# A change to a kernel

A Trainium2 kernel in raw Bass. Each change is traced through the code before it is run; then its result is given, and at the end why.

## The inputs

The reference program's inputs, by name, type and shape:

~~~text
L0_attn_x: float32 [2, 1024, 256]
L0_attn_Wq: float32 [256, 256]
L0_attn_Wk: float32 [256, 256]
L0_attn_Wv: float32 [256, 256]
L0_attn_Wp: float32 [256, 256]
L0_attn_bp: float32 [256]
L0_ffn_W_fc: float32 [1024, 256]
L0_ffn_W_proj: float32 [256, 1024]
L1_attn_wq_a: float32 [192, 256]
L1_attn_q_a_ln_w: float32 [192]
L1_attn_wq_b: float32 [3072, 192]
L1_attn_wkv_a: float32 [128, 256]
L1_attn_kv_a_ln_w: float32 [64]
L1_attn_wkv_b: float32 [4096, 64]
L1_attn_wo: float32 [256, 2048]
L1_ffn_w1: float32 [704, 256]
L1_ffn_w2: float32 [704, 256]
L1_ffn_w3: float32 [256, 704]
~~~

## The kernel

This version passes the check below. Parts that the changes do not touch are left out, as marked.

~~~python
import concourse.bass as bass
from concourse import mybir
from contextlib import ExitStack
F32 = mybir.dt.float32
F32R = mybir.dt.float32r
BF16 = mybir.dt.bfloat16
ALU = mybir.AluOpType
ACT = mybir.ActivationFunctionType
AX = mybir.AxisListType
P = 128
B, T, E = 2, 1024, 256
NT = T // P
KE = E // P
HALF = 512
# ... lines 15 to 22 left out
TOK_B = TOK_G // 2
# ... lines 24 to 29 left out
QL, KL = 192, 64
# ... lines 31 to 43 left out
class Phase:
# ... lines 45 to 48 left out
    def sem(self, name):
        s = self.ctx.enter_context(self.nc.semaphore(f"{self.tag}_{name}"))
        self.sems.append(s)
        return s
    def part(self, tag):
# ... lines 54 to 108 left out
def act_high(e, banks, units, turned, high):
    for u, (srcs, hi, _) in enumerate(units):
        e.wait_ge(turned, u + 1)
        m, n = srcs[0].shape[-1], srcs[0].shape[0] * len(srcs)
        e.activation(hi, banks[u % len(banks)][0:m, 0:n], ACT.Copy).then_inc(high, 1)
def dve_low(e, banks, units, high, low):
    for u, (srcs, hi, lo) in enumerate(units):
# ... lines 116 to 119 left out
        e.tensor_tensor(lo, banks[u % len(banks)][0:m, 0:n], hi[0:m].bitcast(F32), ALU.subtract).then_inc(low, 1)
# ... lines 121 to 155 left out
def weights0(nc, C, W, Wq, Wk, Wv, Wp, Wfc, Wproj):
    with Phase(nc, "w0") as ph:
# ... lines 158 to 198 left out
        with nc.Block() as block:
# ... lines 200 to 214 left out
            def _(e):
                link = chained(e, step)
                def ternary(src, dst, came, made):
# ... lines 218 to 226 left out
                    link(e.tensor_tensor(pos[:, :, :], pos[:, :, :], neg[:, :, :], ALU.subtract))
# ... lines 228 to 237 left out
def layer_norm_engines(ph, C, x, came, xn, xt_h, xt_l, banks):
# ... lines 239 to 247 left out
    def dve(e, link):
# ... lines 249 to 259 left out
        for tt in range(NT):
            e.tensor_scalar(xn[:, tt, :], x[:, tt, :], mv[:, tt, 0:1], rstd[:, tt:tt + 1],
                            ALU.subtract, ALU.mult).then_inc(S["xn_ready"], 1)
# ... lines 263 to 270 left out
def project0(ph, C, W, b, x_in, xt_h, xt_l, x, qk_d, v_d, bias, bp):
# ... lines 272 to 286 left out
    def sync(e):
# ... lines 288 to 291 left out
        for mt in range(4):
# ... lines 293 to 295 left out
            for part, stage in ((0, stage_h), (1, stage_l)):
                e.dma_start(qk_d[part, mt * P:(mt + 1) * P, bass.ds(b * T, T)], stage[:, mt, :].bitcast(F32)).then_inc(stored, 16)
# ... lines 298 to 310 left out
    def project_tensor(e, n):
# ... lines 312 to 317 left out
        if kind == "qk":
            m, t = slice(mt * P, (mt + 1) * P), slice(c * HALF, (c + 1) * HALF)
            ins = accumulate(e, bank[:, :], three_products(
                [(W.qk_h[:, k, m], W.qk_l[:, k, m], xt_h[:, k, t], xt_l[:, k, t]) for k in range(KE)]))
        else:
            for i in range(2):
                t = slice((2 * c + i) * P, (2 * c + i + 1) * P)
# ... lines 325 to 327 left out
    def project_scalar(e, n):
        kind, mt, c = jobs[n]
        e.wait_ge(product, n + 1)
        if kind == "qk":
            e.activation(stage_h[:, mt, c * HALF:(c + 1) * HALF], banks[n % 2][:, :], ACT.Copy,
                         scale=factor(mt)).then_inc(high, 1)
        else:
            e.activation(stage_v[:, c, :], banks[n % 2][:, :], ACT.Copy).then_inc(high, 1)
    def project_vector(e, n):
        kind, mt, c = jobs[n]
        if kind == "qk":
            e.wait_ge(high, n + 1)
            at = slice(c * HALF, (c + 1) * HALF)
            e.scalar_tensor_tensor(out=stage_l[:, mt, at], in0=banks[n % 2][:, :], scalar=factor(mt),
                                   in1=stage_h[:, mt, at].bitcast(F32), op0=ALU.mult,
                                   op1=ALU.subtract).then_inc(low, 1)
# ... lines 344 to 349 left out
def feed0(ph, C, W, before, b, xt_h, xt_l, x, bias, acc_d):
# ... lines 351 to 359 left out
        ph.sem(n) for n in ("up", "relu", "squared", "high", "low", "fourth", "joined"))
    down, sums, root, step, biased, added, out = (
        ph.sem(n) for n in ("down", "sums", "root", "step", "biased", "added", "out"))
# ... lines 363 to 366 left out
    def tensor(e):
        def lift(n):
# ... lines 369 to 371 left out
            t = slice(c * HALF, (c + 1) * HALF)
# ... lines 373 to 375 left out
        def drop(c):
# ... lines 377 to 379 left out
            for i in range(4):
                tt = 4 * c + i
                q = slice(i * P, (i + 1) * P)
# ... lines 383 to 389 left out
                e.matmul(ssq[:, tt:tt + 1], total[:, c, i * P:(i + 1) * P], C.ones[:, 0:1],
                         start=True, stop=True).then_inc(sums, 1)
        for n in range(len(jobs)):
            if n < before.jobs:
                before.project_tensor(e, n)
            lift(n)
            if n == before.jobs:
                drop(0)
        drop(NCH - 1)
    def scalar(e):
        def round_h(n):
            c, m = jobs[n]
            e.wait_ge(squared, n + 1)
            e.activation(h_h[:, c, m, :], h[:, n % RING, :], ACT.Copy).then_inc(high, 1)
            if n >= RING:
                e.wait_ge(joined, n - RING + 1)
            e.activation(sq[:, n % RING, :], h[:, n % RING, :], ACT.Square).then_inc(fourth, 1)
        for n, (c, m) in enumerate(jobs):
            if n < before.jobs:
                before.project_scalar(e, n)
            e.wait_ge(up, n + 1)
            if n >= RING:
                e.wait_ge(squared, n - RING + 1)
            e.activation(r[:, n % RING, :], up_banks[n % 2][:, :], ACT.Relu).then_inc(relu, 1)
            if n >= 2:
                round_h(n - 2)
        for n in range(len(jobs) - 2, len(jobs)):
            round_h(n)
        e.wait_ge(step, 1)
        e.activation(rms[:, :], ms[:, :], ACT.Sqrt).then_inc(root, 1)
    def gpsimd(e):
        for n, (c, m) in enumerate(jobs):
            e.wait_ge(relu, n + 1)
            if n >= RING:
                e.wait_ge(high, n - RING + 1)
                e.wait_ge(low, n - RING + 1)
                e.wait_ge(fourth, n - RING + 1)
            e.tensor_tensor(h[:, n % RING, :], r[:, n % RING, :], r[:, n % RING, :], ALU.mult).then_inc(squared, 1)
    def vector(e):
        for tt in range(NT):
            e.tensor_tensor(x[:, tt, :], x[:, tt, :], bias[:, :], ALU.add).then_inc(biased, 1)
        def join(n):
            c, m = jobs[n]
            e.wait_ge(high, n + 1)
            e.tensor_tensor(h_l[:, c, m, :], h[:, n % RING, :], h_h[:, c, m, :].bitcast(F32),
                            ALU.subtract).then_inc(low, 1)
            e.wait_ge(fourth, n + 1)
            if m == 0:
                e.tensor_copy(total[:, c, :], sq[:, n % RING, :]).then_inc(joined, 1)
            else:
                e.wait_ge(joined, n)
                e.tensor_tensor(total[:, c, :], total[:, c, :], sq[:, n % RING, :], ALU.add).then_inc(joined, 1)
        for n in range(len(jobs) + 2):
            if n < before.jobs:
                before.project_vector(e, n)
            if n >= 2:
                join(n - 2)
        e.wait_ge(sums, NT)
        e.tensor_scalar(ms[:, :], ssq[:, 0:NT], 1.0 / HID0, RMS0_EPS, ALU.mult, ALU.add).then_inc(step, 1)
        e.wait_ge(root, 1)
        e.reciprocal(rms[:, :], rms[:, :]).then_inc(step, 1)
        e.wait_ge(step, 2)
        e.wait_ge(down, NT)
        e.wait_ge(biased, NT)
        for tt in range(NT):
            e.scalar_tensor_tensor(out=x[:, tt, :], in0=down_bank[tt][:, (tt % 2) * E:(tt % 2 + 1) * E],
                                   scalar=rms[:, tt:tt + 1], in1=x[:, tt, :],
                                   op0=ALU.mult, op1=ALU.add).then_inc(added, 1)
    def sync(e):
        acc = acc_d[b].rearrange("(t p) m -> p t m", p=P)
        for n in range(NT // 2):
            t = slice(2 * n, 2 * n + 2)
            e.wait_ge(added, 2 * n + 2)
            e.dma_start(acc[:, t, :], x[:, t, :]).then_inc(out, 16)
        e.wait_ge(out, 16 * (NT // 2))
    return Programs(tensor=tensor, scalar=scalar, gpsimd=gpsimd, vector=vector, sync=sync)
class Core:
    def __init__(self, heads, groups):
        self.heads, self.groups = heads, groups
        self.steps = [(c, hd, 2 * c + i) for c in range(NQC) for hd in range(heads) for i in range(2)]
# ... lines 470 to 476 stand in the diff
    def wide(self, t):
        return sum(self.steps[x % self.SG][2] >= 4 for x in range(t))
    @staticmethod
    def n_units(i):
        return (i + 4) // 4
    def unit0(self, t):
        return t // self.SG * self.UG + sum(self.units[:t % self.SG])
    def iterate(self, e, slot, tail):
        n_it = self.groups // 2
        for t in range(self.SI):
            slot(0, t, False, False)
        for n in range(1, n_it - 1):
            for t in range(self.SI):
                slot(n, t, True, False)
        for t in range(self.SI + tail):
            slot(n_it - 1, t, True, True)
def wait_place(e, core, n, t, later, ot_out):
    tt = t - core.out_lag
    if later and 0 <= tt < core.SI and (tt + 1) % core.per_chunk == 0 and core.steps[tt % core.SG][0] == 0:
        e.wait_ge(ot_out[tt // core.SG], n * 16)
class Soft:
    def __init__(self, ph, core):
        self.core = core
        self.p = ph.sb("p", [P, NPB, T])
        self.pt = ph.sb("pt", [P, 2, core.heads, NT, QC])
        self.nm = ph.sb("nm", [P, NST])
        self.part = ph.sb("part", [P, NST])
        self.halved = ph.sem("halved")
        self.l = ph.sb("l", [P, NST])
        self.rl = ph.sb("rl", [P, NST])
        self.scored = ph.sem("scored")
        self.maxed = ph.sem("maxed")
        self.exped = ph.sem("exped")
        self.recip = ph.sem("recip")
        self.gate = ph.sem("gate")
        self.normed = ph.sem("normed")
        self.turned = ph.sem("turned")
        self.ev_dve = ph.sem("ev_dve")
        self.ev_act = ph.sem("ev_act")
        self.pv = ph.sem("pv")
        self.o_out = ph.sem("o_out")
def softmax_dve(e, C, s, n, t, later):
    core = s.core
    S = n * core.SI + t
    evacuate(e, C, s, n, t, later, 0)
    if t < core.SI:
        c, hd, i = core.steps[t % core.SG]
        e.wait_ge(s.scored, S + 1)
        k = t % NST
        k0, k1 = i // 4 * HALF, (i + 1) * P
        so_far = -MASKED
        if k0:
            so_far = s.part[:, k:k + 1]
            e.tensor_reduce(so_far, C.score[t % 2][:, 0:k0], AX.X, ALU.min).then_inc(s.halved, 1)
            e.wait_ge(s.halved, n * core.wide(core.SI) + core.wide(t + 1))
        tail = C.score[t % 2][:, k0:k1]
        e.tensor_tensor_reduce(out=tail, in0=tail, in1=C.mask_a[:, HALF - (k1 - k0):HALF], scale=1.0,
                               scalar=so_far, op0=ALU.add, op1=ALU.min,
                               accum_out=s.nm[:, k:k + 1]).then_inc(s.maxed, 1)
    if (t >= 1 or later) and t - 1 < core.SI:
        k = (t - 1) % NST
        e.wait_ge(s.exped, S)
        e.reciprocal(s.rl[:, k:k + 1], s.l[:, k:k + 1]).then_inc(s.recip, 1)
def evacuate(e, C, s, n, t, later, parity):
    core = s.core
    tt = t - LAG - (1 - parity)
    if (tt < 0 and not later) or tt >= core.SI:
        return
    c, hd, i = core.steps[tt % core.SG]
    u0 = core.unit0(tt % core.SI) + (0 if tt >= 0 else -2 * core.UG)
    mine = s.ev_act if parity else s.ev_dve
    cc = tt // core.SG * NQC + c
    for w in range(core.n_units(i)):
        if (u0 + w) % 2 != parity:
            continue
        U = n * 2 * core.UG + u0 + w
        e.wait_ge(s.turned, U + 1)
        if later or cc >= 2:
            e.wait_ge(s.pv, n * 2 * NQC + cc - 1)
        k0, k1 = 4 * w, min(4 * w + 4, i + 1)
        dst = s.pt[:, c % 2, hd, k0:k1, (i % 2) * P:(i % 2 + 1) * P]
        src = C.turn[parity][:, 0:(k1 - k0) * P].rearrange("p (k q) -> p k q", q=P)
        if parity:
            e.activation(dst, src, ACT.Copy).then_inc(mine, 1)
# ... lines 561 to 567 left out
        c, hd, i = core.steps[t % core.SG]
# ... lines 569 to 579 left out
    c, hd, i = core.steps[t % core.SG]
# ... lines 581 to 585 left out
def softmax_pe(e, C, s, n, t, later, score, value, width):
# ... lines 587 to 589 left out
        c, hd, i = core.steps[t % core.SG]
# ... lines 591 to 615 left out
    for j in range(core.pieces):
        tt = t - LAG - 2 - j
        if not ((tt >= 0 or later) and tt < core.SI and (tt + 1) % core.per_chunk == 0):
# ... lines 619 to 630 left out
        each = -(-n_k // core.pieces)
# ... lines 632 to 638 left out
def softmax_out(e, C, s, n, t, later, place):
    core = s.core
    tt = t - core.out_lag
    if (tt >= 0 or later) and tt < core.SI and (tt + 1) % core.per_chunk == 0:
# ... lines 643 to 645 left out
        e.activation(place(n, g, c), C.out[(g * NQC + c) % len(C.out)][:, 0:QC], ACT.Copy).then_inc(s.o_out, 1)
# ... lines 647 to 680 left out
        which = extra(at, g, t)
# ... lines 682 to 686 left out
    which = maxima_of(M_TURN, g, t)
# ... lines 688 to 699 left out
def attend0(nc, C, qk_d, v_d, ot_d, m_d):
    with Phase(nc, "a0") as ph:
        RM = 48
        raw = [ph.sb(f"raw_{n}", [P, H0, TOK_B]) for n in "qk"]
# ... lines 704 to 706 left out
        part = ph.sb("part", [P, G0, 4])
# ... lines 708 to 743 left out
        def rows(hd):
            return slice(64 * (hd // 2), 64 * (hd // 2) + 64)
        with nc.Block() as block:
            @block.sync
            def _(e):
                def load(g):
                    wait(e, ordered, 2 * g)
                    for m, parts in ((0, (0, 1, 0)), (1, (0, 0, 1))):
                        for blk in range(2):
                            for rep, part_ in enumerate(parts):
# ... lines 754 to 756 left out
                                e.dma_start(raw[m][r0:r0 + D0, :, :], src[:, :, at:at + TOK_B]).then_inc(landed[m], 16)
# ... lines 758 to 795 left out
            def _(e):
                def reorder(g):
                    wait(e, b_scored, (g - 2) * SLOTS)
                    for m in range(2):
                        e.wait_ge(landed[m], (g + 1) * 96)
                        src = raw[m][:, :, :].rearrange("p j t -> p t j")
# ... lines 802 to 815 left out
                e.memset(raw[0][:, :, :], 0.0).then_inc(cleared, 1)
# ... lines 817 to 833 left out
            def _(e):
                def free_a(*user):
                    r = AT_A[user] - len(a_banks)
                    if r >= 0:
# ... lines 838 to 840 left out
                        elif kind == "turn":
# ... lines 842 to 928 left out
            def _(e):
                def minimum(g, k):
# ... lines 931 to 934 left out
                    if i >= 4 and w == 0:
                        e.tensor_reduce(part[:, hd, i - 4:i - 3], bank[:, 0:n], AX.X, ALU.min).then_inc(a_maxed, 1)
                        return
                    so_far = -MASKED
                    if w:
                        e.wait_ge(a_maxed, g * SLOTS + k - 1)
                        so_far = part[:, hd, i - 4:i - 3]
# ... lines 942 to 944 left out
                def cut(g, c):
# ... lines 946 to 950 left out
                    e.tensor_tensor(m_hl[:, :, 1, :, :], src, m_hl[:, :, 0, :, :].bitcast(F32), ALU.subtract).then_inc(m_cut, 1)
# ... lines 952 to 959 left out
                e.memset(raw[1][:, :, :], -1.0).then_inc(cleared, 1)
# ... lines 961 to 976 left out
            def _(e):
# ... lines 978 to 985 left out
                def maxima_out(g, c):
                    e.wait_ge(m_turned, 2 * g + c + 1)
                    wait(e, m_saved, 16 * (2 * g + c))
                    e.activation(mt[:, :], bank_b("turn", g, c)[0:32, 0:P], ACT.Copy).then_inc(m_out, 1)
                def output(g, c):
                    e.wait_ge(pv, g * KEYS_B + (4, KEYS_B)[c])
                    wait(e, normed, 2 * g + 2 * c - 1)
                    e.activation(oraw[:, c, :], pv_bank[:, :], ACT.Copy).then_inc(o_out, 1)
# ... lines 994 to 1006 left out
def output0(ph, C, w_p, b, ot_d, acc_d, before):
# ... lines 1008 to 1016 left out
    def load(e):
        heads = ot_d[b * NG:(b + 1) * NG].rearrange("g p t -> p g t")
        for n in range(NT // 2):
            t = slice(2 * n * P, (2 * n + 2) * P)
# ... lines 1021 to 1029 left out
        for sem, value in before:
# ... lines 1031 to 1044 left out
def weights1(ph, C, W, wq_a, wkv_a, w1, w2, w3):
# ... lines 1046 to 1049 left out
    part = ph.sb("part", [P, 3])
# ... lines 1051 to 1084 left out
    def tensor(e):
        for m in range(3):
            e.wait_ge(parts, m + 1)
            e.matmul(C.banks[7][:, m:m + 1], C.ones[:, :], part[:, m:m + 1], start=True, stop=True).then_inc(totals, 1)
    def vector(e):
        link = chained(e, step)
        flat = [m[:, :, :].rearrange("p a c -> p (a c)") for m in mats]
        for m in range(3):
            e.wait_ge(came[m], 32 if m < 2 else 16)
            e.tensor_reduce(part[:, m:m + 1], flat[m], AX.X, ALU.add, apply_absolute_value=True).then_inc(parts, 1)
# ... lines 1095 to 1097 left out
        for m in range(3):
            link(e.tensor_scalar(neg[:, :], flat[m], -1.0, limit[:, m:m + 1], ALU.mult, ALU.is_gt))
            link(e.tensor_scalar(flat[m], flat[m], limit[:, m:m + 1], None, ALU.is_gt))
            link(e.tensor_tensor(flat[m], flat[m], neg[:, :], ALU.subtract))
# ... lines 1102 to 1118 left out
def fuse1(ph, C, W, before, q_ln, wq_b, wkv_b, wo, wf_d):
# ... lines 1120 to 1135 left out
    half = QL - P
    sizes = (P, half)
    turn_banks = C.banks[4:8]
    def load(e):
        e.dma_start(ln[:, 0:1], q_ln[0:P].rearrange("(p a) -> p a", a=1)).then_inc(came, 16)
        e.dma_start(ln[0:half, 1:2], q_ln[P:QL].rearrange("(p a) -> p a", a=1)).then_inc(came, 16)
        heads = wq_b.rearrange("(h r) l -> r h l", r=QHEAD)
        e.dma_start(nope[:, :, :], heads[0:NOPE, :, :]).then_inc(came, 16)
        for n, (hd, odd) in enumerate(((1, 0), (1, 1), (0, 0), (0, 1))):
# ... lines 1145 to 1150 left out
    def sync(e):
        for g in range(NG1):
# ... lines 1153 to 1155 left out
            for part in range(2):
                e.dma_start(wf_d[g][half * part:half * (part + 1), 2, :], wf[0:half, g % 2, 1, part, :]).then_inc(stored[g % 2], 16)
# ... lines 1158 to 1160 left out
        for sem, value in before.psum_free:
# ... lines 1162 to 1182 left out
    def vector(e):
        e.wait_ge(came, 16 * 9)
        for g in range(NG1):
# ... lines 1186 to 1191 left out
            for k, m in enumerate(sizes):
                e.wait_ge(high, 2 * g + k + 1)
                e.tensor_tensor(wf[0:m, g % 2, k, 1, :], f[0:m, g % 2, k, :], wf[0:m, g % 2, k, 0, :].bitcast(F32),
                                ALU.subtract).then_inc(low, 1)
    def scalar(e):
        for g in range(NG1):
            if g >= 2:
                e.wait_ge(stored[g % 2], 48 * (g // 2))
            for k, m in enumerate(sizes):
                e.wait_ge(scaled, 2 * g + k + 1)
                e.activation(wf[0:m, g % 2, k, 0, :], f[0:m, g % 2, k, :], ACT.Copy).then_inc(high, 1)
        act_high(e, turn_banks, units, turned, moved)
        for g in range(NG1):
            e.wait_ge(outp, g + 1)
            e.activation(W.wof[:, g, :], C.banks[2 + g % 2][:, 0:E], ACT.Copy).then_inc(kept, 1)
    return Programs(sync=load), Programs(sync=sync, tensor=tensor, vector=vector, scalar=scalar)
def project1(ph, C, W, b, acc_d, cos, sin, kv_ln, x, xt_h, xt_l, ql_h, ql_l, keys, v):
# ... lines 1209 to 1223 left out
    half = QL - P
    vs = ph.sb("vs", [P, NT, KL])
    units = [([qn[:, tt, k * P:(k + 1) * P] for tt in range(4 * c, 4 * c + 4)],
              ql_h[:, k, c * HALF:(c + 1) * HALF], ql_l[0:m, k, c * HALF:(c + 1) * HALF])
             for k, m in ((0, P), (1, half)) for c in range(NCH)]
# ... lines 1229 to 1238 left out
    def tensor(e):
        pe_ln(e)
        e.wait_ge(xt_ready, n_xt)
        for tt in range(NT):
            if tt >= 4:
                e.wait_ge(lat_out, tt - 3)
            t = slice(tt * P, (tt + 1) * P)
            accumulate(e, banks[tt % 4][:, 0:LAT], three_products(
                [(xt_h[:, k, t], xt_l[:, k, t], W.lat_h[:, k, :], W.lat_l[:, k, :]) for k in range(KE)])).then_inc(product, 1)
    def scalar(e):
        act_ln(e)
        for tt in range(NT):
            e.wait_ge(product, tt + 1)
            e.activation(lat[:, tt, :], banks[tt % 4][:, 0:LAT], ACT.Copy).then_inc(lat_out, 1)
# ... lines 1253 to 1265 left out
    def gpsimd(e):
        link = chained(e, pool_step)
        link(e.memset(ql_l[half:P, 1, :].bitcast(F32), 0.0))
# ... lines 1269 to 1274 left out
        for k, at in ((kk[0], KL), (kk[1], 0)):
            link(e.tensor_tensor(k[:, :, at:at + R], rot[:, 0, :, :], rot[:, 1, :, :], ALU.subtract))
# ... lines 1277 to 1294 left out
        for sem, value in before.psum_free:
# ... lines 1296 to 1302 left out
def feed1(ph, C, W, before, b, xt_h, xt_l, x, acc_d):
# ... lines 1304 to 1308 left out
        ph.sem(n) for n in ("up", "gated", "hidden", "high", "low", "down", "added", "out"))
# ... lines 1310 to 1312 left out
    def tensor(e):
        for sem, value in before.psum_free:
            e.wait_ge(sem, value)
        def lift(n):
            c, m = jobs[n]
            if n >= 2:
                e.wait_ge(hidden, n - 1)
            t = slice(c * HALF, (c + 1) * HALF)
            for j in range(2):
                w = [W.w12[:, k, (j * HT1 + m) * P:(j * HT1 + m + 1) * P] for k in range(KE)]
                ins = accumulate(e, up_banks[n % 2][j][:, :],
                                 [(w[k], xt[:, k, t]) for k in range(KE) for xt in (xt_h, xt_l)])
            ins.then_inc(up, 1)
        def drop(c):
            e.wait_ge(high, (c + 1) * HT1)
            e.wait_ge(low, (c + 1) * HT1)
            for i in range(4):
                tt = 4 * c + i
                q = slice(i * P, (i + 1) * P)
                accumulate(e, down_bank[tt][:, (tt % 2) * E:(tt % 2 + 1) * E],
                           [(hh[:, m, q], W.w3[:, m, :]) for m in range(HT1) for hh in (h_h, h_l)]).then_inc(down, 1)
        for n in range(len(jobs)):
            lift(n)
            if n >= HT1 and n % HT1 == 1:
                drop(n // HT1 - 1)
        drop(NCH - 1)
    def scalar(e):
        def round_h(n):
            c, m = jobs[n]
            e.wait_ge(hidden, n + 1)
            if c:
                e.wait_ge(down, 4)
            e.activation(h_h[:, m, :], h[:, n % RING, :], ACT.Copy).then_inc(high, 1)
        for n in range(len(jobs)):
            e.wait_ge(up, n + 1)
            if n >= RING:
                e.wait_ge(hidden, n - RING + 1)
            e.activation(gate[:, n % RING, :], up_banks[n % 2][0][:, :], ACT.Sigmoid).then_inc(gated, 1)
            if n >= 1:
                round_h(n - 1)
        round_h(len(jobs) - 1)
    def vector(e):
        def rest_h(n):
            c, m = jobs[n]
            e.wait_ge(high, n + 1)
            if c:
                e.wait_ge(down, 4)
            e.tensor_tensor(h_l[:, m, :], h[:, n % RING, :], h_h[:, m, :].bitcast(F32), ALU.subtract).then_inc(low, 1)
        for n in range(len(jobs)):
            e.wait_ge(gated, n + 1)
            if n >= RING:
                e.wait_ge(high, n - RING + 1)
                e.wait_ge(low, n - RING + 1)
            e.tensor_tensor(h[:, n % RING, :], up_banks[n % 2][1][:, :], gate[:, n % RING, :], ALU.mult).then_inc(hidden, 1)
            if n >= 1:
                rest_h(n - 1)
        rest_h(len(jobs) - 1)
        for tt in range(NT):
            e.wait_ge(down, tt + 1 if tt % 2 else tt + 2)
            e.tensor_tensor(x[:, tt, :], down_bank[tt][:, (tt % 2) * E:(tt % 2 + 1) * E], x[:, tt, :],
                            ALU.add).then_inc(added, 1)
    def sync(e):
        acc = acc_d[b].rearrange("(t p) m -> p t m", p=P)
        for n in range(NT // 2):
            t = slice(2 * n, 2 * n + 2)
            e.wait_ge(added, 2 * n + 2)
            e.dma_start(acc[:, t, :], x[:, t, :]).then_inc(out, 16)
        e.wait_ge(out, 16 * (NT // 2))
    made = Programs(tensor=tensor, scalar=scalar, vector=vector, sync=sync)
    made.psum_free = [(added, NT)]
    return made
PREP = 16
def attend1(nc, C, b, wf_d, rows_cos, rows_sin, ql_h, ql_l, keys, v, ot_d):
    core = Core(G1, NG1)
    assert core.SG == PREP
    with Phase(nc, "a1") as ph:
        s = Soft(ph, core)
        q = [[[ph.sb(f"q{u}{hd}{part}", [P, T], F32R) for part in "hl"] for hd in range(2)] for u in range(2)]
        wf = [ph.sb(f"wf{u}", [P, 3, 2 * P], F32R) for u in range(2)]
        raw, swap = ph.sb("raw", [P, T]), ph.sb("swap", [P, T])
        ct, st = ph.sb("ct", [P, T]), ph.sb("st", [P, T])
        ot = ph.sb("ot", [P, 2, T])
        tables = ph.sem("tables")
        wf_in, ot_out = [ph.sem("wf_in0"), ph.sem("wf_in1")], [ph.sem("ot_out0"), ph.sem("ot_out1")]
        lifted = ph.sem("lifted")
        raw_out = ph.sem("raw_out")
        swapped = ph.sem("swapped")
        roped = ph.sem("roped")
        qhi = ph.sem("qhi")
        qlo = ph.sem("qlo")
        PE_ROWS = (slice(64, 128), slice(0, 64))
        LAT_ROWS = (slice(0, 64), slice(64, 128))
        def place(g, k):
            return C.banks[k % 4] if isinstance(g, int) and g == 0 else C.prep
        def prep_pe(e, g, u, k, later):
# ... lines 1408 to 1421 stand in the diff
            accumulate(e, place(g, k)[:, :], [
                (wf[u][:, a, m], x[:, kt, t])
                for a, kt, x in ((0, 0, ql_h), (0, 0, ql_l), (1, 0, ql_h), (2, 1, ql_h), (2, 1, ql_l))]).then_inc(lifted, 1)
        def wf_count(g, u):
            return (g - u) * 8 + 16
        def prep_act(e, g, u, k, later):
# ... lines 1428 to 1435 stand in the diff
                e.wait_ge(lifted, g * 4 + k + 1)
                t = slice((k - 2) * HALF, (k - 1) * HALF)
                for hd in range(2):
# ... lines 1439 to 1477 stand in the diff
            g = t // PREP
            return n * 2 + g + 1, (g + 1) % 2, at[t % PREP]
        with nc.Block() as block:
            @block.sync
            def _(e):
                def load(g, u, later):
                    if later:
# ... lines 1485 to 1494 stand in the diff
                load(0, 0, 0)
                e.dma_start(ct[:, :], rows_cos).then_inc(tables, 16)
                e.dma_start(st[:, :], rows_sin).then_inc(tables, 16)
                exchange(0)
                load(1, 1, 0)
                exchange(1)
                for n in range(1, NG1 // 2):
                    load(n * 2, 0, 1)
                    exchange(n * 2)
                    load(n * 2 + 1, 1, 1)
                    store(n * 2 - 2, 0)
                    exchange(n * 2 + 1)
                    store(n * 2 - 1, 1)
                for u in range(2):
                    store(NG1 - 2 + u, u)
                for u in range(2):
                    e.wait_ge(ot_out[u], 16 * (NG1 // 2))
            @block.tensor
            def _(e):
                def score(g, hd, i, k0, k1):
                    qh, ql = q[g][hd]
                    kh, kl = keys[hd]
                    a = slice(i * P, (i + 1) * P)
                    return [(qh[:, a], kh[:, k0:k1]), (ql[:, a], kh[:, k0:k1]), (qh[:, a], kl[:, k0:k1])]
                def value(g, hd, k):
                    return v[:, k, :]
# ... lines 1521 to 1528 stand in the diff
                        prep_pe(e, *nxt, True)
                for k in range(4):
                    prep_pe(e, 0, 0, k, False)
                core.iterate(e, slot, core.out_lag + 1)
            @block.vector
            def _(e):
                def slot(n, t, later, last):
                    softmax_dve(e, C, s, n, t, later)
                    nxt = next_pair(n, t, last, AT_DVE)
                    if nxt:
                        prep_dve(e, *nxt)
                for k in (2, 3):
                    prep_dve(e, 0, 0, k)
                e.wait_ge(tables, 32)
                for k in range(6):
                    rotate(e, 0, k)
                for k in (4, 5):
                    prep_dve(e, 0, 0, k)
                core.iterate(e, slot, core.out_lag + 1)
            @block.scalar
            def _(e):
                def place(n, g, c):
                    return ot[:, g % 2, c * QC:(c + 1) * QC]
                def slot(n, t, later, last):
                    wait_place(e, core, n, t, later, ot_out)
                    softmax_out(e, C, s, n, t, later, place)
                    softmax_act(e, C, s, n, t, later)
                    nxt = next_pair(n, t, last, AT_ACT)
                    if nxt:
                        prep_act(e, *nxt, True)
                for k in range(6):
                    prep_act(e, 0, 0, k, False)
                core.iterate(e, slot, core.out_lag + 1)
            @block.gpsimd
            def _(e):
                def slot(n, t, later, last):
                    if t < core.SI:
                        softmax_pool(e, s, n, t)
                    nxt = next_pair(n, t, last, AT_POOL)
                    if nxt:
                        g, _, k = nxt
                        rotate(e, g, k)
                e.wait_ge(tables, 32)
                core.iterate(e, slot, 0)
def output1(nc, C, W, b, ot_d, acc_d, out_d):
    with Phase(nc, "o1") as ph:
        x = ph.sb("x", [P, NT, E])
        ot = ph.sb("ot", [P, NG1, T])
        came = [ph.sem(f"came{i}") for i in range(NT)]
        product, added, out = (ph.sem(n) for n in ("product", "added", "out"))
        with nc.Block() as block:
            @block.sync
            def _(e):
                def pair(a, n):
                    return a[:, 2 * n:2 * n + 2, :]
                acc = acc_d[b].rearrange("(t p) m -> p t m", p=P)
                heads = ot_d[bass.ds(b * NG1, NG1)].rearrange("g p t -> p g t")
                for tt in range(NT):
                    t = slice(tt * P, (tt + 1) * P)
                    e.dma_start(ot[:, :, t], heads[:, :, t]).then_inc(came[tt], 16)
                    if tt % 2 == 0:
                        e.dma_start(pair(x, tt // 2), pair(acc, tt // 2)).then_inc(came[tt], 16)
                for n in range(NT // 2):
                    e.wait_ge(added, 2 * n + 2)
                    e.dma_start(pair(out_d[b].rearrange("(t p) m -> p t m", p=P), n), pair(x, n)).then_inc(out, 16)
                e.wait_ge(out, 16 * (NT // 2))
            @block.tensor
            def _(e):
                for tt in range(NT):
                    e.wait_ge(came[tt], 16 if tt % 2 else 32)
                    accumulate(e, C.banks[tt][:, 0:E],
                               [(ot[:, g, tt * P:(tt + 1) * P], W.wof[:, g, :]) for g in range(NG1)]).then_inc(product, 1)
            @block.vector
            def _(e):
                for tt in range(NT):
                    if tt % 2 == 0:
                        e.wait_ge(came[tt], 32)
                    e.wait_ge(product, tt + 1)
                    e.tensor_tensor(x[:, tt, :], C.banks[tt][:, 0:E], x[:, tt, :], ALU.add).then_inc(added, 1)
class Named:
    pass
def program(nc, x, Wq, Wk, Wv, Wp, bp, Wfc, Wproj, wq_a, q_ln, wq_b, wkv_a, kv_ln, wkv_b, wo, w1, w2, w3,
# ... lines 1611 to 1619 left out
    with ExitStack() as ctx:
# ... lines 1621 to 1633 left out
        with ExitStack() as layer:
# ... lines 1635 to 1638 left out
            with ExitStack() as dense:
# ... lines 1640 to 1649 left out
                with nc.Fori(0, B) as b:
                    with Phase(nc, "d0") as ph:
                        p = project0(ph.part("p0"), C, W, b, x_in, xt_h, xt_l, xb, qk_d, v_d, bias, bp)
                        run(nc, p, feed0(ph.part("f0"), C, W, p, b, xt_h, xt_l, xb, bias, acc_d))
# ... lines 1654 to 1659 left out
            with Phase(nc, "ww") as ph:
                w = weights1(ph.part("w1"), C, W, wq_a, wkv_a, w1, w2, w3)
                outputs = [output0(ph.part(f"o0b{b}"), C, w_p, b, ot_d, acc_d, w.psum_free) for b in range(B)]
                turn = w.turn([free for _, rest in outputs for free in rest.psum_free])
                load, fuse = fuse1(ph.part("fu"), C, W, turn, q_ln, wq_b, wkv_b, wo, wf_d)
                run(nc, w, outputs[0][0], outputs[1][0], load, outputs[0][1], outputs[1][1], turn, fuse)
            with nc.Fori(0, B) as b:
                with ExitStack() as batch:
# ... lines 1668 to 1670 left out
                    keys = [[bsb(f"k{i}{part}", [P, T], F32R) for part in "hl"] for i in range(2)]
                    v = bsb("v", [P, NT, KL])
                    with ExitStack() as dense:
# ... lines 1674 to 1677 left out
                        with Phase(nc, "d1") as ph:
                            p = project1(ph.part("p1"), C, W, b, acc_d, cos, sin, kv_ln, xb, xt_h, xt_l, ql_h, ql_l, keys, v)
                            f = feed1(ph.part("f1"), C, W, p, b, xt_h, xt_l, xb, acc_d)
                            run(nc, p, f, turn1(ph.part("t1"), C, p, f))
# ... lines 1682 to 1706 left out
~~~

## The check

Each version is built for the chip and then run in the instruction-level simulator with its race detector on. The run must end, and the outputs must be finite and agree with the reference within bounds. A version can fail by a data race, a semaphore race, a deadlock, NaN or inf, wrong values, a read of memory that it has not written, or a refusal by the build. The simulator fills memory that was never written with NaN and refuses most reads of bytes that still belong to an earlier tile.

## Change 1, to the kernel above

~~~diff
--- before.py
+++ after.py
@@ -470,7 +470,7 @@
         self.SG = len(self.steps)
         self.SI = 2 * self.SG
         self.per_chunk = 2 * heads
-        self.pieces = self.per_chunk - 1
+        self.pieces = 1
         self.out_lag = LAG + 2 + self.pieces
         self.units = [self.n_units(i) for _, _, i in self.steps]
         self.UG = sum(self.units)
@@ -1408,14 +1408,14 @@
             if k == 0:
                 e.wait_ge(wf_in[u], wf_count(g, u))
                 if later:
-                    e.wait_ge(qlo, g * 6)
+                    e.wait_ge(qlo, g * 8)
             elif not later:
                 pass
             elif k <= 2:
                 e.wait_ge(raw_out, g * 2 + k)
             else:
-                e.wait_ge(qhi, g * 6 + 2)
-                e.wait_ge(qlo, g * 6 + 2)
+                e.wait_ge(qhi, g * 8 + 2)
+                e.wait_ge(qlo, g * 8 + 2)
             c = k % 2
             m = slice(P, 2 * P) if k < 2 else slice(0, P)
             t = slice(c * HALF, (c + 1) * HALF)
@@ -1428,8 +1428,8 @@
             if k < 2:
                 e.wait_ge(lifted, g * 4 + k + 1)
                 if later and k == 0:
-                    e.wait_ge(qhi, g * 6)
-                    e.wait_ge(qlo, g * 6)
+                    e.wait_ge(qhi, g * 8)
+                    e.wait_ge(qlo, g * 8)
                 t = slice(k * HALF, (k + 1) * HALF)
                 e.activation(raw[:, t], place(g, k)[:, :], ACT.Copy).then_inc(raw_out, 1)
             elif k < 4:
@@ -1439,39 +1439,40 @@
                     r = LAT_ROWS[hd]
                     e.activation(q[u][hd][0][r, t], place(g, k)[r, :], ACT.Copy).then_inc(qhi, 1)
             else:
-                hd = k - 4
-                r = PE_ROWS[hd]
-                e.wait_ge(roped, g * 6 + 6)
-                e.activation(q[u][hd][0][r, :], raw[r, :], ACT.Copy).then_inc(qhi, 1)
+                half = k - 4
+                t = slice(half * HALF, (half + 1) * HALF)
+                e.wait_ge(roped, g * 6 + 3 * half + 3)
+                for hd in range(2):
+                    r = PE_ROWS[hd]
+                    e.activation(q[u][hd][0][r, t], raw[r, t], ACT.Copy).then_inc(qhi, 1)
         def prep_dve(e, g, u, k):
-            if k < 4:
-                e.wait_ge(qhi, g * 6 + 2 * (k - 1))
-                t = slice((k - 2) * HALF, (k - 1) * HALF)
-                for hd in range(2):
+            e.wait_ge(qhi, g * 8 + 2 * (k - 1))
+            half = k % 2
+            t = slice(half * HALF, (half + 1) * HALF)
+            for hd in range(2):
+                if k < 4:
                     r = LAT_ROWS[hd]
-                    e.tensor_tensor(q[u][hd][1][r, t], place(g, k)[r, :], q[u][hd][0][r, t].bitcast(F32),
-                                    ALU.subtract).then_inc(qlo, 1)
-            else:
-                hd = k - 4
-                r = PE_ROWS[hd]
-                e.wait_ge(qhi, g * 6 + 5 + hd)
-                e.tensor_tensor(q[u][hd][1][r, :], raw[r, :], q[u][hd][0][r, :].bitcast(F32),
-                                ALU.subtract).then_inc(qlo, 1)
+                    whole = place(g, k)[r, :]
+                else:
+                    r = PE_ROWS[hd]
+                    whole = raw[r, t]
+                e.tensor_tensor(q[u][hd][1][r, t], whole, q[u][hd][0][r, t].bitcast(F32), ALU.subtract).then_inc(qlo, 1)
         def rotate(e, g, k):
-            t = slice((k % 2) * HALF, (k % 2 + 1) * HALF)
-            if k < 2:
-                e.wait_ge(swapped, (g + 1) * 64)
+            half, part = k // 3, k % 3
+            t = slice(half * HALF, (half + 1) * HALF)
+            if part == 0:
+                e.wait_ge(swapped, (2 * g + half + 1) * 64)
                 e.tensor_tensor(swap[:, t], swap[:, t], st[:, t], ALU.mult).then_inc(roped, 1)
-            elif k < 4:
-                e.wait_ge(raw_out, g * 2 + 2)
+            elif part == 1:
+                e.wait_ge(raw_out, g * 2 + half + 1)
                 e.tensor_tensor(raw[:, t], raw[:, t], ct[:, t], ALU.mult).then_inc(roped, 1)
             else:
                 e.wait_ge(roped, g * 6 + k)
                 e.tensor_tensor(raw[:, t], raw[:, t], swap[:, t], ALU.add).then_inc(roped, 1)
-        AT_PE = {0: 0, 2: 1, 4: 2, 6: 3}
-        AT_ACT = {0: 0, 2: 1, 4: 2, 6: 3, 12: 4, 13: 5}
-        AT_DVE = {5: 2, 7: 3, 13: 4, 14: 5}
-        AT_POOL = {4: 0, 5: 1, 6: 2, 7: 3, 8: 4, 9: 5}
+        AT_PE = {0: 0, 1: 1, 3: 2, 5: 3}
+        AT_ACT = {0: 0, 1: 1, 3: 2, 5: 3, 6: 4, 9: 5}
+        AT_DVE = {4: 2, 6: 3, 7: 4, 10: 5}
+        AT_POOL = {2: 0, 3: 1, 4: 2, 5: 3, 6: 4, 7: 5}
         def next_pair(n, t, last, at):
             if t >= core.SI or t % PREP not in at or (last and t >= PREP):
                 return None
@@ -1485,10 +1486,12 @@
                         e.wait_ge(lifted, (g - 1) * 4)
                     e.dma_start(wf[u][:, :, :].bitcast(F32), wf_d[g]).then_inc(wf_in[u], 16)
                 def exchange(g):
-                    e.wait_ge(raw_out, (g + 1) * 2)
-                    for r in range(0, P, 64):
-                        e.dma_start(swap[r:r + 32, :], raw[r + 32:r + 64, :]).then_inc(swapped, 16)
-                        e.dma_start(swap[r + 32:r + 64, :], raw[r:r + 32, :]).then_inc(swapped, 16)
+                    for half in range(2):
+                        t = slice(half * HALF, (half + 1) * HALF)
+                        e.wait_ge(raw_out, 2 * g + half + 1)
+                        for r in range(0, P, 64):
+                            e.dma_start(swap[r:r + 32, t], raw[r + 32:r + 64, t]).then_inc(swapped, 16)
+                            e.dma_start(swap[r + 32:r + 64, t], raw[r:r + 32, t]).then_inc(swapped, 16)
                 def store(g, u):
                     e.wait_ge(s.o_out, (g + 1) * NQC)
                     e.dma_start(ot_d[b * NG1 + g], ot[:, u, :]).then_inc(ot_out[u], 16)
@@ -1521,8 +1524,8 @@
                 def slot(n, t, later, last):
                     if t < core.SI and t % PREP == 0:
                         g = t // PREP
-                        e.wait_ge(qhi, (n * 2 + g + 1) * 6)
-                        e.wait_ge(qlo, (n * 2 + g + 1) * 6)
+                        e.wait_ge(qhi, (n * 2 + g + 1) * 8)
+                        e.wait_ge(qlo, (n * 2 + g + 1) * 8)
                     softmax_pe(e, C, s, n, t, later, score, value, KL)
                     nxt = next_pair(n, t, last, AT_PE)
                     if nxt:
~~~

### Trace

1. The hunks in order.
   - `Core`: `pieces` goes from `per_chunk - 1` to 1. This changes `out_lag`, the split of the value products, and the tail.
   - `prep_pe`: thresholds on `qhi` and `qlo` go from 6 to 8 per pair.
   - `prep_act`: the guard of `raw` moves to 8, and units 4 and 5 now take one half of the columns for both heads.
   - `prep_dve`: the same regrouping, with `qhi` waits in steps of 2.
   - `rotate`: ordered half by half; the waits on `swapped`, `raw_out` and `roped` change.
   - The `AT_*` tables get new slots.
   - `exchange`: two halves of four DMAs each, all on `swapped`.
   - PE `slot`: its waits become multiples of 8.

2. `pieces`. The assertion `core.SG == PREP` fixes 16 steps per pair. With two heads `per_chunk` is 4, so `pieces` was 3, and `out_lag` goes from LAG + 5 to LAG + 3.
   - The value loop runs j = 0 only, at `tt = t - LAG - 2`, with `each = n_k`. A chunk ending at step 3 is multiplied in PE slot LAG + 5. Its evacuations stand no later than DVE slot LAG + 4 and ACT slot LAG + 3, and ACT copies it out in slot LAG + 6.
   - Can the reuse of `pt` now cycle? Chunk cc is first evacuated by DVE in slot 4cc + LAG + 1 and needs `pv` for chunk cc - 2. That chunk ends at step 4cc - 5 and is multiplied in PE slot 4cc + LAG - 3, which is earlier.
   - The waits inside the value loop are left out. The slot order gives no cycle.

3. Counts of `qhi` and `qlo`. ACT units 2, 3, 4 and 5 each increment twice, through `for hd in range(2)`, so `qhi` gains 8 per pair. DVE units 2 to 5 each increment `qlo` twice, also 8.
   - `e.wait_ge(qhi, g * 8 + 2 * (k - 1))` gives +2, +4, +6 and +8 for k = 2, 3, 4 and 5, each exactly after the ACT unit that writes the halves read.
   - PE unit 3 waits for `g * 8 + 2` on both, so unit 2 has left `C.prep`. PE unit 0 waits for `qlo` at `g * 8`, the whole previous pair. These close.

4. Reuse of `raw`. ACT unit 0 waits for `qhi` and `qlo` at `g * 8` before overwriting it.
   - Readers of the old contents are ACT units 4 and 5, counted by `qhi`, and DVE units 4 and 5, counted by `qlo`. The in-place rotation precedes ACT unit 5 by `roped` at `g * 6 + 6`.
   - ACT unit 1 comes later in the same program. With a full count on `swapped`, the DMA readers would also be behind that chain.

5. `roped`. Part 2 waits for `g * 6 + k`: 2 for k = 2 and 5 for k = 5. Both are the number of preceding increments by the same engine within the pair. ACT unit 4 waits for +3 and unit 5 for +6. Pair 0 is rotated by DVE and later pairs by GpSimd, and the reuse of `raw` separates them. The elementwise counts close.

6. New slots, for a cycle.
   - PE 0 lifts unit 0, ACT 0 copies, PE 1 lifts unit 1, ACT 1 copies, PE 3 lifts unit 2, ACT 3 rounds, DVE 4 takes the rest, and PE 5 lifts unit 3.
   - GpSimd rotates half 0 in slots 2 to 4, and ACT 6 waits for it. Half 1 is rotated in slots 5 to 7, and ACT 9 waits for it. DVE 7 and 10 follow ACT 6 and 9.
   - `softmax_dve` shows the reciprocal for step t in DVE slot t + 1, so if the softmax work of GpSimd slot 4 follows it, DVE slot 5 is needed, still ahead of ACT 6. Slot 7 needs DVE 8, ahead of ACT 9.
   - The body of `softmax_pool` is left out; no printed wait closes a cycle.
   - In the preamble, ACT unit 4 waits for `roped` 3 from DVE, whose needs are `tables`, `raw_out` and `swapped`. It can proceed.

7. `exchange`. Half 0 waits `e.wait_ge(raw_out, 2 * g + half + 1)` and issues four DMAs, each `.then_inc(swapped, 16)`: 64 in all. Half 1 waits for `raw_out` at 2g + 2 and issues four more on the same semaphore.
   - For g = 0, half 0 goes at `raw_out` 1 and half 1 at `raw_out` 2. The second increment comes from ACT unit 1, which in the preamble waits only for `lifted` at 2. Nothing there waits for `swapped`, and the sync program has no wait on `swapped` between the halves.
   - All eight DMAs can therefore be in flight together.

8. The consumer. `rotate` part 0 of half 0 runs `e.wait_ge(swapped, (2 * g + half + 1) * 64)`, which is 64 for pair 0. Does 64 mean that half 0 has landed?
   - With eight DMAs pending, the value 64 can be made of 48 from half 0 and 16 from half 1, or of partial engine counts from all eight.
   - The Trainium skill, on DMA bandwidth and descriptors, says that completion is not FIFO per issuing engine, and that two DMAs in flight sharing one semaphore let an early wait pass on the later one's increments. Issue from one queue therefore does not rescue the count.
   - The tensor `swap[:, 0:512]` can then be multiplied while a DMA is still writing it, and part 1 can overwrite `raw[:, 0:512]` while a DMA is still reading it.

9. Does a middle pair order the halves? For g = 3, half 0 is awaited at 448. ACT slot 1 raises `raw_out` to 8 and releases half 1, while GpSimd waits for 448 in slot 2. ACT slot 1 has no wait that depends on this half's `swapped`. PE unit 1 waits for `raw_out` at 7 only, a mark that half 0's DMAs have not even started from. The ambiguity recurs in every pair.
   - The half 1 wait, 128 for pair 0, is sound: exactly eight DMAs make it, and the next pair's are held behind `raw_out`, thence `qhi` and `roped`.
   - The old code was sound because its only wait was for all four DMAs of a pair, `(g + 1) * 64`, and the next exchange stood behind that same chain.

10. Remaining places. The operands of the half-width cuts have 64 partitions by 512 columns. `raw[r, t]` and `q[u][hd][0][r, t]` start at the same partition, so the two SBUF inputs of the VectorE instruction share a quadrant. The DMA slices keep partitions in dim 0. PE `slot` waits for `(n * 2 + g + 1) * 8`, matching step 3. None of these fails.

11. Weighing. Buffer reuse, counts on compute engines and slot order hold in the printed lines. The fault is the intermediate wait on `swapped`, which increments of half 0 and half 1 can both meet, already in the preamble for pair 0. It follows from the ordering alone on every schedule; the data race on `swap` and `raw` is its consequence. The forecast is a semaphore race reported on `swapped`.

Verdict before the run: it fails with a semaphore race (chance of passing: 6 in 100).

### Result

The version failed with a semaphore race.

~~~text
SemaphoreRace: DVE (I-9983) waits for semaphore $108 a1_swapped >= 64, which can be met by SP (I-7583) (incremented it to 16), SP (I-7584) (incremented it to 32), SP (I-7585) (incremented it to 48), SP (I-7586) (incremented it to 64) and also by SP (I-7588) (incremented it to 80), SP (I-7589) (incremented it to 96), SP (I-7590) (incremented it to 112), SP (I-7591) (incremented it to 128): on hardware the wait may pass after either.
~~~

## Trying a fix

Steps 7 and 8 found this: DVE I-9983 is `rotate`'s wait for 64; SP I-7583 to I-7586 are half 0's DMAs, I-7588 to I-7591 half 1's. Each half needs its own semaphore; both can then stay in flight, as the change intends.

~~~diff
--- before.py
+++ after.py
@@ -1397,5 +1397,5 @@
         lifted = ph.sem("lifted")
         raw_out = ph.sem("raw_out")
-        swapped = ph.sem("swapped")
+        swapped = [ph.sem("swapped0"), ph.sem("swapped1")]
         roped = ph.sem("roped")
         qhi = ph.sem("qhi")
@@ -1462,5 +1462,5 @@
             t = slice(half * HALF, (half + 1) * HALF)
             if part == 0:
-                e.wait_ge(swapped, (2 * g + half + 1) * 64)
+                e.wait_ge(swapped[half], (g + 1) * 64)
                 e.tensor_tensor(swap[:, t], swap[:, t], st[:, t], ALU.mult).then_inc(roped, 1)
             elif part == 1:
@@ -1491,6 +1491,6 @@
                         e.wait_ge(raw_out, 2 * g + half + 1)
                         for r in range(0, P, 64):
-                            e.dma_start(swap[r:r + 32, t], raw[r + 32:r + 64, t]).then_inc(swapped, 16)
-                            e.dma_start(swap[r + 32:r + 64, t], raw[r:r + 32, t]).then_inc(swapped, 16)
+                            e.dma_start(swap[r:r + 32, t], raw[r + 32:r + 64, t]).then_inc(swapped[half], 16)
+                            e.dma_start(swap[r + 32:r + 64, t], raw[r:r + 32, t]).then_inc(swapped[half], 16)
                 def store(g, u):
                     e.wait_ge(s.o_out, (g + 1) * NQC)
~~~

Each semaphore gains 64 per pair from exactly four DMAs, so `(g + 1) * 64` needs every one. The next pair's increments on it stand behind `raw_out`, ACT unit 0's `qhi` and `qlo` waits, and `roped`, hence behind this wait. The patch costs one more semaphore, still collected by `ph.sem`. The remaining risk is a second fault in left-out softmax lines affected by `pieces = 1`; the printed counts close, so a pass is likely. Chance of passing: 88 in 100.

The patched version passed the check.

The pass confirms that a semaphore per half cures the fault: both halves may still be in flight, no order is added, and one more semaphore is used. The sentence "Each half needs its own semaphore" was too strict: a wait in `exchange` for half 0's full count before half 1 starts would also order the increments, giving up that overlap (not run). The risk that the forecast left to unprinted softmax lines did not show; no run tested `pieces = 1` alone, and the patched version was not run on a chip.

## Why change 1 failed

An increment that a wait does not count is safe when ordered after the wait or after the increments counted; half 1's were ordered after neither. The Trainium skill's page on DMA bandwidth and descriptors supplies the reason: DMAs in flight on one semaphore can fill each other's count. Before the change, `rotate` waited for the pair's whole exchange. With the change, a chip could multiply stale parts of `swap`, or overwrite `raw` under a DMA that still reads it (not run).

The trace in hindsight. The trace's forecast was right, and steps 7 and 8 decided it.

Step 9's middle pair recounts correctly: for g = 3, half 0 is awaited at 448 and ACT unit 1 brings `raw_out` to 8.

One clause of step 9 is false: `raw_out` at 7 is `2 * g + half + 1` for g = 3 and half 0, so it is exactly the mark that releases half 0's DMAs. Reaching it does not show that they have landed, so the step's conclusion stands.

Step 6's list of what DVE needs in the preamble leaves out `qhi` at 2 and 4, for which the two `prep_dve` calls before `rotate` wait. ACT units 2 and 3 raise it ahead of unit 4, so no cycle follows.

Step 2 left the value loop's waits unverified, and step 6 the body of `softmax_pool`; both rested on left-out lines. The patched version passed with `pieces = 1`, the counts of 8 and the new `AT_*` slots together, so the check found no fault in them.

To carry over. When one DMA exchange is split into parts that are awaited separately, check whether later parts can be in flight before an intermediate count is met. If they can, that count on a shared semaphore does not say which part landed.
